# A change to a kernel

A Trainium2 kernel in raw Bass. Each change is traced through the code before it is run; then its result is given, and at the end why.

## The inputs

From the reference program:

~~~python
kernel_name = 'mk_audio_tower_d1_tok_audfeat512_r4_7a560d'
~~~

The reference program's inputs, by name, type and shape:

~~~text
x: float32 [8, 750, 128]
L0_tok_W: float32 [128, 640]
L0_tok_b: float32 [128]
L0_tok_gamma: float32 [128]
L0_tok_beta: float32 [128]
L0_attn_Wq: float32 [128, 128]
L0_attn_bq: float32 [128]
L0_attn_Wk: float32 [128, 128]
L0_attn_bk: float32 [128]
L0_ffn_pos_w: float32 [128, 1, 3]
L0_ffn_pos_b: float32 [128]
L0_ffn_qkv_w: float32 [384, 128]
L0_ffn_qkv_b: float32 [384]
L0_ffn_wo_w: float32 [128, 128]
L0_ffn_wo_b: float32 [128]
~~~

## The kernel

This version passes the check below. Parts that the changes do not touch are left out, as marked.

~~~python
from contextlib import ExitStack
import concourse.bass as bass
from concourse import mybir
P = 128
F32 = mybir.dt.float32
BF16 = mybir.dt.bfloat16
ALU = mybir.AluOpType
ACT = mybir.ActivationFunctionType
AX = mybir.AxisListType
S_AT = (15, 18, 21, 24, 27, 30)
MAX_AT = tuple(j + 2 for j in S_AT)
EXP_AT = tuple(j + 3 for j in S_AT)
P_AT = tuple(j + 4 for j in S_AT)
A_AT = tuple(j + 5 for j in S_AT)
Y_AT = A_AT[-1] + 2
FRONT = {(8, "F"): "h_rows0", (8, "G"): "h_rows1", (12, "F"): "xn_cols0", (12, "G"): "xn_cols1",
         (13, "F"): "q0", (13, "G"): "q1", (14, "F"): "k0", (14, "G"): "k1",
         (Y_AT + 2, "F"): "y_cols0", (Y_AT + 2, "G"): "y_cols1", (Y_AT + 5, "F"): "qh0", (Y_AT + 5, "G"): "qh1",
         (Y_AT + 6, "F"): "kh0", (Y_AT + 6, "G"): "kh1", (Y_AT + 7, "F"): "v0", (Y_AT + 7, "G"): "v1"}
for _t in range(6):
    FRONT |= {(S_AT[_t], "F"): f"S0.{_t}", (S_AT[_t], "G"): f"S1.{_t}",
              (P_AT[_t], "F"): f"P0.{_t}", (P_AT[_t], "G"): f"P1.{_t}", (A_AT[_t], "G"): f"A0.{_t}"}
END = {(53, "F"): "o_cols0", (53, "G"): "o_cols1", (54, "F"): "out0", (54, "G"): "out1"}
SLOT = {name: slot for (_, slot), name in (FRONT | END).items()}
FRONT_NO = {name: n for n, (_, name) in enumerate(sorted(FRONT.items()))}
END_NO = {name: n for n, (_, name) in enumerate(sorted(END.items()))}
FIRST, LAST_PERIOD = 8, 56
def audio_tower_kernel(nc: bass.Bass, x, tok_W, tok_b, tok_gamma, tok_beta, attn_Wq, attn_bq, attn_Wk, attn_bk,
                       pos_w, pos_b, qkv_w, qkv_b, wo_w, wo_b, out):
    B, T, C = x.shape
    TAPS = tok_W.shape[1] // C
    N = T - TAPS + 1
    H2 = N // 2
    NT = -(-N // P)
    NP = NT * P
    LAST = N - (NT - 1) * P
    XR = T // NT
    HEADS = 8
    D = C // HEADS
    DA = D + 1
    SCALE = float(C) ** -0.5
    EPS = 1e-5
    WEIGHT_LOADS = 16
    TPB = HEADS * NT
    BIG = float(2.0 ** 80)
    assert N == 2 * H2 and XR * NT == T and C == P and H2 <= 512 and NT == 6 and B % 2 == 0
    PAIRS = ((0, 0), (0, 1), (0, 2), (1, 0), (1, 1), (2, 0))
    RQ = len(PAIRS) * D
    NF, NE = len(FRONT), len(END)
    qk_parts = nc.dram_tensor("qk_parts", [B, 2, 3, C, NP], BF16, kind="Internal").ap()
    def front_no(fb, name):
        n = FRONT_NO[name]
        return n if isinstance(fb, int) and fb == 0 else (NF + NE) * fb - NE + n
    def end_no(b, name):
        before = 0 if isinstance(b, int) and b == B - 1 else NF
        return (NF + NE) * (b + 1) - NE + before + END_NO[name]
    with ExitStack() as ctx:
        def sb(name, shape, dt=F32):
            return ctx.enter_context(nc.sbuf_tensor(name, shape, dt))
        def sem(name):
            return ctx.enter_context(nc.semaphore(name))
        pair = [ctx.enter_context(nc.psum_tensor(f"pair{i}", [P, 2, 512], F32)) for i in range(4)]
        ident = sb("ident", [P, P])
        ident_bf = sb("ident_bf", [P, P], BF16)
# ... lines 65 to 79 left out
        q2b_s = sb("q2b_s", [P, 1])
        posw1 = sb("posw1", [P, 1])
        real = sb("real", [P, NT])
        neg_half = sb("neg_half", [P, NT])
        x_sb = sb("x_sb", [P, 2, NT, P])
        xT = sb("xT", [P, 2, T])
        hT = sb("hT", [P, B, NP])
        stats = sb("stats", [P, B, 2, 6])
        tok_mv = sb("tok_mv", [P, 2])
        tok_ve = sb("tok_ve", [P, 1])
        tok_rstd = sb("tok_rstd", [P, 1])
        bn_scale = sb("bn_scale", [P, 1])
        bn_tmp = sb("bn_tmp", [P, 1])
        bn_bias = sb("bn_bias", [P, 1])
        hb = sb("hb", [P, NP])
        h1 = sb("h1", [P, NT, P])
        h2 = sb("h2", [P, NT, P])
        ln_stats = sb("ln_stats", [P, NT, 6])
        ln_mv = sb("ln_mv", [P, NT, 2])
        ln_ve = sb("ln_ve", [P, NT])
        ln_pow = sb("ln_pow", [P, NT])
        ln_rstd = sb("ln_rstd", [P, NT])
        xn = sb("xn", [P, NT, P])
# ... lines 103 to 112 left out
        yn = sb("yn", [P, NT, P])
# ... lines 114 to 120 left out
        v_rows = sb("v_rows", [P, NT, P])
        v_aug = sb("v_aug", [P, B, NT, HEADS, DA])
        stack = sb("stack", [P, 2, 2, NP], BF16)
        top_a = sb("top_a", [P, 2, 8])
        top_b = sb("top_b", [P, 2, 8])
        rest = sb("rest", [P, 2, H2])
        shift = sb("shift", [P, 2, RQ + 1], BF16)
        pen = sb("pen", [P, 2, NP], BF16)
        wT = sb("wT", [P, 2, 2, 3 * P])
        o_raw = sb("o_raw", [P, B, NT, HEADS * DA])
        o_inv = sb("o_inv", [P, NT, HEADS])
        o_n = sb("o_n", [P, NT, HEADS, D])
        oT = sb("oT", [P, NP])
# ... lines 134 to 153 left out
        s_hb = sem("h_normalised")
        s_lst = sem("ln_stats_done")
        s_lmv = sem("ln_mv_done")
        s_lve = sem("ln_var_eps")
        s_lpow = sem("ln_power")
        s_lrs = sem("ln_rstd_done")
        s_xn = sem("xn_ready")
        s_yn = sem("yn_ready")
# ... lines 162 to 176 left out
        s_stack = [sem(f"stack{u}_loaded") for u in range(2)]
        s_sc = sem("scores_ready")
        s_ta = sem("top_a_found")
        s_rest = sem("rest_ready")
        s_tb = sem("top_b_found")
        s_shift = sem("shift_ready")
        s_ones = sem("row_of_ones")
        s_row = sem("shift_row")
        s_rowc = sem("shift_row_in_stack")
        s_pen = sem("penalty_ready")
        s_st = sem("masked_scoresT")
        s_wT = sem("weightsT_ready")
        s_pv = sem("head_output")
        s_o = sem("o_raw_ready")
        s_oinv = sem("o_inverse")
        s_on = sem("o_normalised")
        s_res = sem("result_ready")
        s_out = sem("result_stored")
        def halves(ap):
            return ap.rearrange("p (h n) -> p h n", h=2)
        def copied(eng, number):
            eng.wait_ge(s_drain, number + 1)
        def periods(eng_period, eng):
            for j in range(FIRST, TPB):
                eng_period(-1, j, front=0)
            for j in range(FIRST):
                eng_period(0, j, front=None)
            with eng.Fori(0, B - 1) as b:
                for j in range(FIRST, LAST_PERIOD):
                    eng_period(b, j, front=b + 1)
            for j in range(FIRST, LAST_PERIOD):
                eng_period(B - 1, j, front=None)
        def begun(b):
            return not (isinstance(b, int) and b < 0)
        def steps(b, j, lag):
            i = j - lag
            if isinstance(b, int) and (b < 0 or (b == 0 and i < 0) or (b == B - 1 and i >= TPB)):
                return None, None
            return i, b * TPB + i
        def job_at(b, j, slot, front):
            if front is not None and (j, slot) in FRONT:
                return FRONT[j, slot], front, front_no(front, FRONT[j, slot])
            if begun(b) and (j, slot) in END:
                return END[j, slot], b, end_no(b, END[j, slot])
            return None, None, None
        def job_bank(front, name):
            if isinstance(front, int):
                return pair[FRONT_NO[name] // 2 % 2][:, FRONT_NO[name] % 2, :], 4
            numbers = FRONT_NO if name in FRONT_NO else END_NO
            back = [numbers[name] - n for other, n in numbers.items() if SLOT[other] == SLOT[name] and n < numbers[name]]
            return pair[3][:, "FG".index(SLOT[name]), :], min(back, default=1)
        def values_from(h):
            return max(0, DA * (h + 1) - P)
        def apart(ins):
            return ins.wait_op(s_id0, 2, "sem-ge")
# ... lines 232 to 255 left out
            def store_parts(fb):
                for w in range(2):
                    sp.wait_ge(s_p1, 4 * fb + 2 * w + 2)
                    sp.dma_start(qk_parts[fb, w, 0], parts[:, w, 0, :]).then_inc(s_stored, 16)
                for w in range(2):
                    sp.wait_ge(s_p2, 2 * fb + w + 1)
                    sp.dma_start(qk_parts[fb, w, 1], parts[:, w, 1, :]).then_inc(s_stored, 16)
                for w in range(2):
                    sp.wait_ge(s_p3, 2 * fb + w + 1)
                    sp.dma_start(qk_parts[fb, w, 2], parts[:, w, 2, :]).then_inc(s_stored, 16)
# ... lines 266 to 280 left out
            def batch(b):
                for h in range(2, HEADS):
                    load_stack(b, h)
                if not isinstance(b, int):
                    store_parts(b + 1)
                    load_stack(b, HEADS)
                    load_stack(b, HEADS + 1)
                sp.wait_ge(s_res, 2 * b + 2)
                sp.dma_start(out[b, 0:(NT - 1) * P, :].rearrange("(t p) c -> p t c", p=P), res[:, 0:NT - 1, :]
                             ).then_inc(s_out, 16)
                sp.dma_start(out[b, (NT - 1) * P:N, :], res[0:LAST, NT - 1, :]).then_inc(s_out, 16)
# ... lines 292 to 301 left out
        def _(pool):
            nc.gpsimd.memset(ident[:], 0.0).then_inc(s_id0, 1)
            nc.gpsimd.memset(ident_bf[:], 0.0).then_inc(s_id0, 1)
            nc.gpsimd.memset(neg_big[:], 0.0).then_inc(s_id0, 1)
            pool.wait_ge(s_id0, 3)
            nc.gpsimd.affine_select(out=neg_big[:], in_=neg_big[:], compare_op=ALU.not_equal, fill=-BIG,
                                    base=0, pattern=[[-1, P]], channel_multiplier=1).then_inc(s_id, 1)
            nc.gpsimd.affine_select(out=ident[:], in_=ident[:], compare_op=ALU.not_equal, fill=1.0,
                                    base=0, pattern=[[-1, P]], channel_multiplier=1).then_inc(s_id, 1)
            nc.gpsimd.affine_select(out=ident_bf[:], in_=ident_bf[:], compare_op=ALU.not_equal, fill=1.0,
                                    base=0, pattern=[[-1, P]], channel_multiplier=1).then_inc(s_id, 1)
            nc.gpsimd.memset(shift[:], 0.0).then_inc(s_mem, 1)
            nc.gpsimd.memset(real[:], 1.0).then_inc(s_mem, 1)
            nc.gpsimd.memset(neg_half[:], -0.5).then_inc(s_mem, 1)
            nc.gpsimd.memset(hb[:, N:NP], 0.0).then_inc(s_mem, 1)
            nc.gpsimd.memset(qT[:, N:NP], 0.0).then_inc(s_mem, 1)
            nc.gpsimd.memset(prob[:, N:NP], 0.0).then_inc(s_mem, 1)
            nc.gpsimd.memset(yT[:, 0:1], 0.0).then_inc(s_mem, 1)
            nc.gpsimd.memset(y2T[:, N:NP], 0.0).then_inc(s_mem, 1)
            nc.gpsimd.memset(parts[:, :, :, N:NP], 0.0).then_inc(s_mem, 1)
            nc.gpsimd.memset(pen[:, :, N:NP], 1.0).then_inc(s_mem, 1)
            nc.gpsimd.memset(v_aug[:, :, :, :, D:DA], 1.0).then_inc(s_mem, 1)
            pool.wait_ge(s_mem, 11)
            nc.gpsimd.affine_select(out=real[:], in_=real[:], compare_op=ALU.is_ge, fill=0.0, base=N - 1,
                                    pattern=[[-P, NT]], channel_multiplier=-1).then_inc(s_mem, 1)
            pool.wait_ge(s_w, 16 * WEIGHT_LOADS)
            nc.gpsimd.tensor_scalar(bq_s[:], vec[:, 3:4], SCALE, None, ALU.mult).then_inc(s_small, 1)
            nc.gpsimd.tensor_scalar(q2b_s[:], qkvb[:, 0, :], SCALE, None, ALU.mult).then_inc(s_small, 1)
            nc.gpsimd.tensor_scalar(posw1[:], posw[:, 1:2], 1.0, None, ALU.add).then_inc(s_small, 1)
            pool.wait_ge(s_bagg, 2)
            nc.gpsimd.tensor_tensor(tok_rstd[:], tok_ve[:], neg_half[:, 0:1], ALU.pow).then_inc(s_bpow, 1)
            pool.wait_ge(s_mem, 12)
            pool.wait_ge(s_small, 3)
            def front_ops(j, fb):
                for ln, at in ((0, 10), (1, Y_AT)):
                    if j == at:
                        pool.wait_ge(s_lmv, NT * (2 * fb + ln + 1))
                        apart(nc.gpsimd.tensor_scalar(ln_ve[:], ln_mv[:, :, 1], EPS, None, ALU.add)).then_inc(s_lve, 1)
                        pool.wait_ge(s_lve, 2 * fb + ln + 1)
                        nc.gpsimd.tensor_tensor(ln_pow[:], ln_ve[:], neg_half[:], ALU.pow).then_inc(s_lpow, 1)
                        pool.wait_ge(s_lpow, 2 * fb + ln + 1)
                        nc.gpsimd.tensor_tensor(ln_rstd[:], ln_pow[:], real[:], ALU.mult).then_inc(s_lrs, 1)
                if j - 1 in A_AT:
                    t = A_AT.index(j - 1)
                    copied(pool, front_no(fb, f"A0.{t}"))
                    nc.gpsimd.tensor_tensor(h2[:, t, :], att[:], h1[:, t, :], ALU.add).then_inc(s_h2, 1)
                if j == Y_AT + 1:
                    pool.wait_ge(s_h2, NT * fb + NT)
                    for t in range(NT):
                        nc.gpsimd.tensor_tensor(hT[:, fb, P * t:P * (t + 1)], h2[:, t, :], wob_row[:], ALU.add
                                                ).then_inc(s_resid, 1)
                for w, name, at in ((0, "qh1", Y_AT + 6), (1, "kh1", Y_AT + 7)):
                    if j == at:
                        copied(pool, front_no(fb, name))
                        nc.gpsimd.tensor_tensor(rem[:, w, :], qf[:, w, :], parts[:, w, 0, 0:N], ALU.subtract
                                                ).then_inc(s_rem, 1)
                    if j == at + 1:
                        pool.wait_ge(s_rem, 2 * fb + w + 1)
                        pool.wait_ge(s_p2, 2 * fb + w + 1)
                        nc.gpsimd.tensor_tensor(parts[:, w, 2, 0:N], rem[:, w, :], parts[:, w, 1, 0:N], ALU.subtract
                                                ).then_inc(s_p3, 1)
                if j in (Y_AT + 8, Y_AT + 9):
                    f = j - Y_AT - 8
                    copied(pool, front_no(fb, "v1"))
                    for t in range(3 * f, 3 * f + 3):
                        nc.gpsimd.tensor_tensor(v_aug[:, fb, t, :, 0:D], v_rows[:, t, :].rearrange("p (h d) -> p h d", d=D),
                                                vb_row[:].rearrange("p (h d) -> p h d", d=D), ALU.add).then_inc(s_v, 1)
            def period(b, j, front):
                i, n = steps(b, j, 1)
                if i is not None:
                    s = i % 2
                    pool.wait_ge(s_ta, n + 1)
                    if not (isinstance(b, int) and b == 0 and i < 2):
                        pool.wait_ge(s_row, n - 1)
                    apart(nc.gpsimd.tensor_scalar(shift[:, s, RQ:RQ + 1], top_a[:, s, 0:1], -1.0, None, ALU.mult)
                          ).then_inc(s_shift, 1)
                if front is not None:
                    front_ops(j, front)
                if begun(b) and j in (55,):
                    copied(pool, end_no(b, "out1"))
                    pool.wait_ge(s_out, 32 * b + 16)
                    for f in range(2):
                        nc.gpsimd.tensor_tensor(res[:, 3 * f:3 * f + 3, :].rearrange("p t c -> p (t c)"),
                                                proj[:, 3 * f:3 * f + 3, :].rearrange("p t c -> p (t c)"),
                                                hT[:, b, 3 * P * f:3 * P * (f + 1)], ALU.add).then_inc(s_res, 1)
            periods(period, pool)
        @block.tensor
        def _(pe):
            def mm(o, l, r, start=True, stop=True):
                return nc.tensor.matmul(o, lhsT=l, rhs=r, start=start, stop=stop, skip_group_check=True)
            pe.wait_ge(s_w, 16 * WEIGHT_LOADS)
            pe.wait_ge(s_id, 3)
            for c in range(TAPS):
                last = nc.tensor.transpose(pair[0][:, c // 3, P * (c % 3):P * (c % 3 + 1)], W_rows[:, c, :], ident[:])
            last.then_inc(s_wt, 1)
            for j in range(3):
                nc.tensor.transpose(pair[1][:, 0, P * j:P * (j + 1)], qkv_rows[:, j, :], ident[:])
            nc.tensor.transpose(pair[1][:, 1, 0:P], wo_rows[:], ident[:]).then_inc(s_wt, 1)
            pe.wait_ge(s_wc, 4)
            def tok(p, first):
                for u in range(2):
# ... lines 403 to 405 left out
                    for t in range(NT):
                        last = nc.tensor.transpose(pair[u][:, t // 3, XR * (t % 3):XR * (t % 3 + 1)],
                                                   x_sb[0:XR, u, t, :], ident[0:XR, 0:XR])
                    last.then_inc(s_xps, 1)
                for u in range(2):
                    pe.wait_ge(s_xT, 2 * p + u + 1)
                    if not first:
                        pe.wait_ge(s_h, 2 * p + u - 1)
                    for f in range(2):
                        for c in range(TAPS):
                            last = mm(pair[2 + u][:, f, 0:H2], W_cols[:, c, :], xT[:, u, H2 * f + c:H2 * f + c + H2],
                                      c == 0, c == TAPS - 1)
                    last.then_inc(s_conv, 1)
            tok(0, True)
            with pe.Fori(1, B // 2) as p:
# ... lines 421 to 423 left out
            obank = pair[3][:, 1, 3 * P:4 * P]
            def turn(bank, blocks, src):
                for n, t in enumerate(blocks):
                    last = nc.tensor.transpose(bank[:, P * n:P * (n + 1)], src(t), ident[:])
                return last
            HALF = (range(0, 3), range(3, NT))
            def job(b, j, slot, front):
                name, fb, number = job_at(b, j, slot, front)
                if name is None:
                    return
                kind = name.split(".")[0][:-1]
                bank, back = job_bank(front, name)
                i, n = steps(b, j, 4)
                if slot == "G" and i is not None:
                    pe.wait_ge(s_o, n + 1)
                if name in ("q0", "S0.0", "out0") or kind == "A":
                    pe.wait_ge(s_drain, number)
                elif not isinstance(number, int) or number >= back:
                    pe.wait_ge(s_drain, number - back + 1)
                half = int(name.split(".")[0][-1])
                t = int(name.split(".")[1]) if "." in name else None
                tokens = slice(H2 * half, H2 * (half + 1))
                if kind == "h_rows":
                    pe.wait_ge(s_hb, fb + 1)
                    last = turn(bank, HALF[half], lambda t: hb[:, P * t:P * (t + 1)])
                elif kind == "xn_cols":
                    pe.wait_ge(s_xn, fb + 1)
                    last = turn(bank, HALF[half], lambda t: xn[:, t, :])
                elif kind == "q":
                    last = mm(bank[:, 0:H2], Wq_sb[:], xnT[:, tokens])
                elif kind == "k":
                    last = mm(bank[:, 0:H2], Wk_sb[:], xnT[:, tokens])
                elif kind == "S":
                    last = mm(bank[:, 0:H2], qT[:, P * t:P * (t + 1)], kT[:, tokens])
                elif kind == "P":
                    pe.wait_ge(s_prob, NT * fb + t + 1)
                    last = turn(bank, HALF[half], lambda j: prob[:, P * j:P * (j + 1)])
                elif kind == "A":
                    for k in range(NT):
                        last = mm(bank[:, 0:P], probT[:, k, :], xn[:, k, :], k == 0, k == NT - 1)
                elif kind == "y_cols":
                    pe.wait_ge(s_yn, fb + 1)
                    last = turn(bank, HALF[half], lambda t: yn[:, t, :])
                elif kind in ("qh", "kh"):
                    pe.wait_ge(s_y2, fb + 1)
                    last = mm(bank[:, 0:H2], qkv_cols[:, ("qh", "kh").index(kind), :], y2T[:, tokens])
                elif kind == "v":
                    for n, k in enumerate(HALF[half]):
                        last = mm(bank[:, P * n:P * (n + 1)], y2T[:, P * k:P * (k + 1)], qkv_cols[:, 2, :])
                elif kind == "o_cols":
                    pe.wait_ge(s_on, fb + 1)
                    last = turn(bank, HALF[half], lambda t: o_n[:, t, :, :].rearrange("p h d -> p (h d)"))
                elif kind == "out":
                    for n, k in enumerate(HALF[half]):
                        last = mm(bank[:, P * n:P * (n + 1)], oT[:, P * k:P * (k + 1)], wo_cols[:])
                last.then_inc(s_full, 1)
            def period(b, j, front):
                i, n = steps(b, j, 0)
                if i is not None:
                    s, u = i % 2, (i // NT) % 2
                    if i % NT == 0:
                        pe.wait_ge(s_stack[u], 96 * (b * (HEADS // 2) + i // (2 * NT) + 1))
                    if isinstance(b, int) and b == 0 and i == 0:
                        pe.wait_ge(s_ones, 1)
                        pe.wait_ge(s_drain, NF)
                    if not (isinstance(b, int) and b == 0 and i < 2):
                        pe.wait_ge(s_pen, n - 1)
                    for f in range(2):
                        last = mm(pair[s][:, f, 0:H2], stack[0:RQ, u, 0, P * (i % NT):P * (i % NT + 1)],
                                  stack[0:RQ, u, 1, H2 * f:H2 * (f + 1)])
                    last.then_inc(s_sc, 1)
                job(b, j, "F", front)
                i, n = steps(b, j, 2)
                if i is not None:
                    s, u = i % 2, (i // NT) % 2
                    pe.wait_ge(s_rowc, n + 1)
                    pe.wait_ge(s_pen, n + 1)
                    if not (isinstance(b, int) and b == 0 and i < 1):
                        pe.wait_ge(s_wT, n)
                    for f in range(2):
                        o = pair[2][:, f, :]
                        for k in range(3):
                            keys = slice(P * (3 * f + k), P * (3 * f + k + 1))
                            dst = o[:, P * k:P * (k + 1)]
                            mm(dst, stack[0:RQ + 1, u, 1, keys], stack[0:RQ + 1, u, 0, P * (i % NT):P * (i % NT + 1)],
                               True, False)
                            last = mm(dst, pen[:, s, keys], neg_big[:], False, True)
                    last.then_inc(s_st, 1)
                i, n = steps(b, j, 1)
                if i is not None:
                    pe.wait_ge(s_shift, n + 1)
                    pe.wait_ge(s_rest, n + 1)
                    mm(pair[i % 2][0:RQ + 1, 0, 3 * P:4 * P], shift[:, i % 2, :], ident_bf[:]).then_inc(s_row, 1)
                job(b, j, "G", front)
                i, n = steps(b, j, 3)
                if i is not None:
                    s, u = i % 2, (i // NT) % 2
                    if i % TPB == 0:
                        pe.wait_ge(s_v, NT * (b + i // TPB + 1))
                    pe.wait_ge(s_wT, n + 1)
                    if not (isinstance(b, int) and b == 0 and i < 1):
                        pe.wait_ge(s_o, n)
                    name, _, number = job_at(b, j - 1, "G", front)
                    if name is not None:
                        copied(pe, number)
                    first = values_from((i // NT) % HEADS)
                    for k in range(NT):
                        last = mm(obank, wT[:, s, k // 3, P * (k % 3):P * (k % 3 + 1)],
                                  v_aug[:, b + i // TPB, k, :, :].rearrange("p h d -> p (h d)")[:, first:first + P],
                                  k == 0, k == NT - 1)
                    last.then_inc(s_pv, 1)
            periods(period, pe)
        @block.scalar
        def _(act):
            act.wait_ge(s_wt, 2)
            nc.scalar.activation(W_cols[:, 0:3, :], pair[0][:, 0, 0:3 * P], ACT.Copy).then_inc(s_wc, 1)
            nc.scalar.activation(W_cols[:, 3:TAPS, :], pair[0][:, 1, 0:(TAPS - 3) * P], ACT.Copy).then_inc(s_wc, 1)
            nc.scalar.activation(qkv_cols[:], pair[1][:, 0, 0:3 * P], ACT.Copy).then_inc(s_wc, 1)
            nc.scalar.activation(wo_cols[:], pair[1][:, 1, 0:P], ACT.Copy).then_inc(s_wc, 1)
            def tok(p, first):
                for u in range(2):
                    act.wait_ge(s_xps, 2 * p + u + 1)
                    if not first:
                        act.wait_ge(s_conv, 2 * p + u - 1)
                    nc.scalar.activation(halves(xT[:, u, :]), pair[u][:, :, 0:T // 2], ACT.Copy).then_inc(s_xT, 1)
                for u in range(2):
                    act.wait_ge(s_conv, 2 * p + u + 1)
                    nc.scalar.activation(halves(hT[:, 2 * p + u, 0:N]), pair[2 + u][:, :, 0:H2], ACT.Relu,
                                         bias=vec[:, 0:1]).then_inc(s_h, 1)
            tok(0, True)
            with act.Fori(1, B // 2) as p:
                tok(p, False)
            act.wait_ge(s_bn, 1)
            act.wait_ge(s_small, 3)
            act.wait_ge(s_mem, 12)
            def copy_out(b, j, slot, front):
                name, fb, number = job_at(b, j, slot, front)
                if name is None:
                    return
                act.wait_ge(s_full, number + 1)
                bank, _ = job_bank(front, name)
                kind = name.split(".")[0][:-1]
                half = int(name.split(".")[0][-1])
                t = int(name.split(".")[1]) if "." in name else None
                tokens = slice(H2 * half, H2 * (half + 1))
                tiles = slice(3 * half, 3 * half + 3)
                width = 3 * P
                at = width * half
                wide, product = bank[:, 0:width], bank[:, 0:H2]
                if kind == "h_rows":
                    ins = nc.scalar.activation(h1[:, tiles, :], wide, ACT.Copy)
                elif kind == "xn_cols":
                    ins = nc.scalar.activation(xnT[:, at:at + width], wide, ACT.Copy)
                elif kind == "q":
                    ins = nc.scalar.activation(qT[:, tokens], product, ACT.Identity, bias=bq_s[:], scale=SCALE)
                elif kind == "k":
                    ins = nc.scalar.activation(kT[:, tokens], product, ACT.Identity, bias=vec[:, 4:5])
                elif kind == "S":
                    if half == 0 and not (isinstance(fb, int) and t == 0):
                        act.wait_ge(s_prob, NT * fb + t)
                    ins = nc.scalar.activation(att_sc[:, tokens], product, ACT.Copy)
                elif kind == "P":
                    ins = nc.scalar.activation(probT[:, tiles, :], wide, ACT.Copy)
                elif kind == "A":
                    act.wait_ge(s_rinv, NT * fb + t + 1)
                    if not (isinstance(fb, int) and t == 0):
                        act.wait_ge(s_h2, NT * fb + t)
                    ins = nc.scalar.activation(att[:], bank[:, 0:P], ACT.Copy, scale=row_inv[:, t % 2:t % 2 + 1])
                elif kind == "y_cols":
                    ins = nc.scalar.activation(yT[:, 1 + at:1 + at + width], wide, ACT.Copy)
                elif kind == "qh":
                    if half == 0 and not isinstance(fb, int):
                        act.wait_ge(s_stored, 96 * fb)
                    nc.scalar.activation(parts[:, 0, 0, tokens], product, ACT.Identity, bias=q2b_s[:], scale=SCALE
                                         ).then_inc(s_p1, 1)
                    ins = nc.scalar.activation(qf[:, 0, tokens], product, ACT.Identity, bias=q2b_s[:], scale=SCALE)
                elif kind == "kh":
                    nc.scalar.activation(parts[:, 1, 0, tokens], product, ACT.Identity, bias=qkvb[:, 1, :]
                                         ).then_inc(s_p1, 1)
                    ins = nc.scalar.activation(qf[:, 1, tokens], product, ACT.Identity, bias=qkvb[:, 1, :])
                elif kind == "v":
                    ins = nc.scalar.activation(v_rows[:, tiles, :], wide, ACT.Copy)
                elif kind == "o_cols":
                    ins = nc.scalar.activation(oT[:, at:at + width], wide, ACT.Copy)
                elif kind == "out":
                    ins = nc.scalar.activation(proj[:, tiles, :], wide, ACT.Copy)
                ins.then_inc(s_drain, 1)
            def period(b, j, front):
                if front is not None and j == FIRST:
                    nc.scalar.activation(hb[:, 0:N], hT[:, front, 0:N], ACT.Identity, bias=bn_bias[:],
                                         scale=bn_scale[:]).then_inc(s_hb, 1)
                i, n = steps(b, j, 2)
                if i is not None:
                    act.wait_ge(s_row, n + 1)
                    nc.scalar.activation(stack[RQ:RQ + 1, (i // NT) % 2, 0, P * (i % NT):P * (i % NT + 1)],
                                         pair[i % 2][RQ:RQ + 1, 0, 3 * P:4 * P], ACT.Copy).then_inc(s_rowc, 1)
                i, n = steps(b, j, 2)
                if i is not None:
                    s = i % 2
                    act.wait_ge(s_tb, n + 1)
                    if not (isinstance(b, int) and b == 0 and i < 2):
                        act.wait_ge(s_st, n - 1)
                    nc.scalar.activation(halves(pen[:, s, 0:N]), pair[s][:, :, 0:H2], ACT.Relu,
                                         bias=top_b[:, s, 7:8], scale=-1.0).then_inc(s_pen, 1)
                copy_out(b, j - 1, "F", front)
                i, n = steps(b, j, 3)
                if i is not None:
                    act.wait_ge(s_st, n + 1)
                    if not (isinstance(b, int) and b == 0 and i < 2):
                        act.wait_ge(s_pv, n - 1)
                    nc.scalar.activation(wT[:, i % 2], pair[2][:, :, 0:3 * P], ACT.Exp).then_inc(s_wT, 1)
                i, n = steps(b, j, 4)
                if i is not None:
                    h = (i // NT) % HEADS
                    at = 3 * P + DA * h - values_from(h)
                    act.wait_ge(s_pv, n + 1)
                    nc.scalar.activation(o_raw[:, b + i // TPB, i % NT, DA * h:DA * (h + 1)],
                                         pair[3][:, 1, at:at + DA], ACT.Copy).then_inc(s_o, 1)
                copy_out(b, j - 1, "G", front)
                if front is not None and j in EXP_AT:
                    t = EXP_AT.index(j)
                    act.wait_ge(s_nmax, NT * front + t + 1)
                    if not (isinstance(front, int) and t == 0):
                        act.wait_ge(s_rinv, NT * front + t)
                    nc.scalar.activation(prob[:, 0:N], att_sc[:], ACT.Exp, bias=neg_max[:],
                                         accum_out=row_sum[:]).then_inc(s_prob, 1)
                if front is not None and j == Y_AT + 3:
                    copied(act, front_no(front, "y_cols1"))
                    nc.scalar.activation(y2a[:], yT[:, 1:N + 1], ACT.Identity, bias=vec[:, 5:6],
                                         scale=posw1[:]).then_inc(s_y2a, 1)
            periods(period, act)
        @block.vector
        def _(dve):
            nc.vector.memset(stack[RQ:RQ + 1, :, 1, :], 1.0).then_inc(s_ones, 1)
            with dve.Fori(0, B // 2) as p:
                for u in range(2):
                    dve.wait_ge(s_h, 2 * p + u + 1)
                    for f in range(2):
                        nc.vector.bn_stats(stats[:, 2 * p + u, f, :], hT[:, 2 * p + u, H2 * f:H2 * (f + 1)]
                                           ).then_inc(s_bst, 1)
            dve.wait_ge(s_bst, 2 * B)
            nc.vector.bn_aggr(tok_mv[:], stats[:].rearrange("p b f s -> p (b f s)")).then_inc(s_bagg, 1)
            dve.wait_ge(s_bagg, 1)
            nc.vector.tensor_scalar(tok_ve[:], tok_mv[:, 1:2], EPS, None, ALU.add).then_inc(s_bagg, 1)
            dve.wait_ge(s_bpow, 1)
            dve.wait_ge(s_w, 16 * WEIGHT_LOADS)
            nc.vector.tensor_tensor(bn_scale[:], tok_rstd[:], vec[:, 1:2], ALU.mult).then_inc(s_bagg, 1)
            dve.wait_ge(s_bagg, 3)
            nc.vector.tensor_tensor(bn_tmp[:], tok_mv[:, 0:1], bn_scale[:], ALU.mult).then_inc(s_bagg, 1)
            dve.wait_ge(s_bagg, 4)
            nc.vector.tensor_tensor(bn_bias[:], vec[:, 2:3], bn_tmp[:], ALU.subtract).then_inc(s_bn, 1)
            dve.wait_ge(s_small, 3)
            def front_ops(j, slot, fb):
                at = j, slot
                for ln, src, dst, stats_at, mv_at, out_at, done in (
                        (0, h1, xn, {(9, "b"): (0, 1, 2), (10, "a"): (3, 4, 5)}, {(10, "b"): range(NT)}, 11, s_xn),
                        (1, h2, yn, {(A_AT[t] + 2, "a"): (t,) for t in range(NT)},
                         {(A_AT[t] + 2, "b"): (t,) for t in range(NT)}, Y_AT + 1, s_yn)):
                    for t in stats_at.get(at, ()):
                        if ln == 0:
                            if t in (0, 3):
                                copied(dve, front_no(fb, f"h_rows{t // 3}"))
                        else:
                            dve.wait_ge(s_h2, NT * fb + t + 1)
                        nc.vector.bn_stats(ln_stats[:, t, :], src[:, t, :]).then_inc(s_lst, 1)
                    for t in mv_at.get(at, ()):
                        dve.wait_ge(s_lst, NT * (2 * fb + ln) + t + 1)
                        apart(nc.vector.bn_aggr(ln_mv[:, t, :], ln_stats[:, t, :])).then_inc(s_lmv, 1)
                    if j == out_at:
                        if slot == "a":
                            dve.wait_ge(s_lmv, NT * (2 * fb + ln + 1))
                            dve.wait_ge(s_lrs, 2 * fb + ln + 1)
                        for t in range(3 * (slot == "b"), 3 * (slot == "b") + 3):
                            last = nc.vector.tensor_scalar(dst[:, t, :], src[:, t, :], ln_mv[:, t, 0:1],
                                                           ln_rstd[:, t:t + 1], ALU.subtract, ALU.mult)
                        if slot == "b":
                            last.then_inc(done, 1)
                if slot == "a" and j in MAX_AT:
                    t = MAX_AT.index(j)
                    copied(dve, front_no(fb, f"S1.{t}"))
                    nc.vector.tensor_reduce(neg_max[:], att_sc[:], AX.X, ALU.max, negate=True).then_inc(s_nmax, 1)
                if slot == "a" and j - 1 in EXP_AT:
                    t = EXP_AT.index(j - 1)
                    dve.wait_ge(s_prob, NT * fb + t + 1)
                    nc.vector.reciprocal(row_inv[:, t % 2:t % 2 + 1], row_sum[:]).then_inc(s_rinv, 1)
                if at == (Y_AT + 4, "a"):
                    dve.wait_ge(s_y2a, fb + 1)
                    nc.vector.scalar_tensor_tensor(y2b[:], yT[:, 0:N], posw[:, 0:1], y2a[:], ALU.mult, ALU.add
                                                   ).then_inc(s_y2b, 1)
                if at == (Y_AT + 4, "b"):
                    dve.wait_ge(s_y2b, fb + 1)
                    nc.vector.scalar_tensor_tensor(y2T[:, 0:N], yT[:, 2:N + 2], posw[:, 2:3], y2b[:],
                                                   ALU.mult, ALU.add).then_inc(s_y2, 1)
                for w, at_w in ((0, (Y_AT + 7, "a")), (1, (Y_AT + 8, "a"))):
                    if at == at_w:
                        dve.wait_ge(s_rem, 2 * fb + w + 1)
                        if w == 0 and not isinstance(fb, int):
                            dve.wait_ge(s_stored, 96 * fb)
                        nc.vector.tensor_copy(parts[:, w, 1, 0:N], rem[:, w, :]).then_inc(s_p2, 1)
            def period(b, j, front):
                i, n = steps(b, j, 1)
                started = not (isinstance(b, int) and b == 0 and i is not None and i < 2)
                if i is not None:
                    s = i % 2
                    scores = pair[s][:, :, 0:H2]
                    dve.wait_ge(s_sc, n + 1)
                    if started:
                        dve.wait_ge(s_shift, n - 1)
                    apart(nc.vector.max(top_a[:, s, :], scores)).then_inc(s_ta, 1)
                if front is not None:
                    front_ops(j, "a", front)
                if begun(b) and j == 52:
                    dve.wait_ge(s_o, (b + 1) * TPB)
                    nc.vector.reciprocal(o_inv[:].rearrange("p t h -> p (t h)"),
                                         o_raw[:, b].rearrange("p t (h d) -> p (t h) d", d=DA)[:, :, D]
                                         ).then_inc(s_oinv, 1)
                if i is not None:
                    dve.wait_ge(s_ta, n + 1)
                    apart(nc.vector.match_replace(rest[:], top_a[:, s, :], scores, -3.0e38)).then_inc(s_rest, 1)
                if front is not None:
                    front_ops(j, "b", front)
                if begun(b) and j == 52:
                    dve.wait_ge(s_oinv, b + 1)
                    nc.vector.tensor_tensor(o_n[:].rearrange("p t h d -> p (t h) d"),
                                            o_raw[:, b].rearrange("p t (h d) -> p (t h) d", d=DA)[:, :, 0:D],
                                            o_inv[:].rearrange("p t h -> p (t h)").unsqueeze(2).broadcast_to(
                                                [P, NT * HEADS, D]), ALU.mult).then_inc(s_on, 1)
                if i is not None:
                    dve.wait_ge(s_rest, n + 1)
                    if started:
                        dve.wait_ge(s_pen, n - 1)
                    apart(nc.vector.max(top_b[:, s, :], rest[:])).then_inc(s_tb, 1)
            periods(period, dve)
_INS = ['x', 'L0_tok_W', 'L0_tok_b', 'L0_tok_gamma', 'L0_tok_beta', 'L0_attn_Wq', 'L0_attn_bq', 'L0_attn_Wk',
        'L0_attn_bk', 'L0_ffn_pos_w', 'L0_ffn_pos_b', 'L0_ffn_qkv_w', 'L0_ffn_qkv_b', 'L0_ffn_wo_w', 'L0_ffn_wo_b']
_OUTS = [((8, 746, 128), 'float32')]
def kernel(**inputs):
# ... lines 761 to 766 left out
    for name in _INS:
        a = _np.ascontiguousarray(inputs[name])
        arrays[f"in_{name}_dram"] = a
        args.append(nc.dram_tensor(f"in_{name}_dram", a.shape, _mybir.dt.from_np(a.dtype), kind="ExternalInput").ap())
    for i, (shape, dtype) in enumerate(_OUTS):
        dt = _mybir.dt.from_np(_np.dtype(dtype))
        args.append(nc.dram_tensor(f"out_{i}_dram", shape, dt, kind="ExternalOutput").ap())
# ... lines 774 to 778 left out
~~~

## The check

Each version is built for the chip and then run in the instruction-level simulator with its race detector on. The run must end, and the outputs must be finite and agree with the reference within bounds. A version can fail by a data race, a semaphore race, a deadlock, NaN or inf, wrong values, a read of memory that it has not written, or a refusal by the build. The simulator fills memory that was never written with NaN and refuses most reads of bytes that still belong to an earlier tile. The race detector takes semaphore waits and drains, with what follows from them, as order. Queue order serves between TensorE's matmuls and transposes, except in the row-tile case below; on another engine it does not order a compute instruction's write after an earlier compute instruction's read, whatever the distance. It also counts as data races, when nothing orders them, two engines on one PSUM bank and 32-partition quadrant, reads included; two matmuls from different row tiles of one tiling mode into one bank and quadrant; and two Pool instructions in which different Q7 cores both read or both write the same 16 partitions, the cores being counted from each operand's start partition. A wait on an engine's compute instruction covers its earlier compute instructions. Most reads of SBUF or PSUM bytes last written under another tensor's name are refused, padding included.

## Change 1, to the kernel above

~~~diff
--- before.py
+++ after.py
@@ -46,6 +46,7 @@
     assert N == 2 * H2 and XR * NT == T and C == P and H2 <= 512 and NT == 6 and B % 2 == 0
     PAIRS = ((0, 0), (0, 1), (0, 2), (1, 0), (1, 1), (2, 0))
     RQ = len(PAIRS) * D
+    HB_AT = 2
     NF, NE = len(FRONT), len(END)
     qk_parts = nc.dram_tensor("qk_parts", [B, 2, 3, C, NP], BF16, kind="Internal").ap()
     def front_no(fb, name):
@@ -83,7 +84,7 @@
         neg_half = sb("neg_half", [P, NT])
         x_sb = sb("x_sb", [P, 2, NT, P])
         xT = sb("xT", [P, 2, T])
-        hT = sb("hT", [P, B, NP])
+        hT = sb("hT", [P, B + 1, NP])
         stats = sb("stats", [P, B, 2, 6])
         tok_mv = sb("tok_mv", [P, 2])
         tok_ve = sb("tok_ve", [P, 1])
@@ -124,7 +125,7 @@
         top_a = sb("top_a", [P, 2, 8])
         top_b = sb("top_b", [P, 2, 8])
         rest = sb("rest", [P, 2, H2])
-        shift = sb("shift", [P, 2, RQ + 1], BF16)
+        shift = sb("shift", [P, 2, RQ + 2], BF16)
         pen = sb("pen", [P, 2, NP], BF16)
         wT = sb("wT", [P, 2, 2, 3 * P])
         o_raw = sb("o_raw", [P, B, NT, HEADS * DA])
@@ -180,7 +181,8 @@
         s_rest = sem("rest_ready")
         s_tb = sem("top_b_found")
         s_shift = sem("shift_ready")
-        s_ones = sem("row_of_ones")
+        s_ones = sem("constant_rows_set")
+        s_shift1 = sem("shift_part1")
         s_row = sem("shift_row")
         s_rowc = sem("shift_row_in_stack")
         s_pen = sem("penalty_ready")
@@ -341,11 +343,18 @@
                         nc.gpsimd.tensor_tensor(ln_pow[:], ln_ve[:], neg_half[:], ALU.pow).then_inc(s_lpow, 1)
                         pool.wait_ge(s_lpow, 2 * fb + ln + 1)
                         nc.gpsimd.tensor_tensor(ln_rstd[:], ln_pow[:], real[:], ALU.mult).then_inc(s_lrs, 1)
+                for ln, at, src, dst, done in ((0, 11, h1, xn, s_xn), (1, Y_AT + 1, h2, yn, s_yn)):
+                    if j == at:
+                        pool.wait_ge(s_lrs, 2 * fb + ln + 1)
+                        for t in range(NT):
+                            apart(nc.gpsimd.tensor_scalar(dst[:, t, :], src[:, t, :], ln_mv[:, t, 0:1],
+                                                          ln_rstd[:, t:t + 1], ALU.subtract, ALU.mult)
+                                  ).then_inc(done, 1)
                 if j - 1 in A_AT:
                     t = A_AT.index(j - 1)
                     copied(pool, front_no(fb, f"A0.{t}"))
                     nc.gpsimd.tensor_tensor(h2[:, t, :], att[:], h1[:, t, :], ALU.add).then_inc(s_h2, 1)
-                if j == Y_AT + 1:
+                if j == Y_AT + 3:
                     pool.wait_ge(s_h2, NT * fb + NT)
                     for t in range(NT):
                         nc.gpsimd.tensor_tensor(hT[:, fb, P * t:P * (t + 1)], h2[:, t, :], wob_row[:], ALU.add
@@ -373,10 +382,18 @@
                     pool.wait_ge(s_ta, n + 1)
                     if not (isinstance(b, int) and b == 0 and i < 2):
                         pool.wait_ge(s_row, n - 1)
-                    apart(nc.gpsimd.tensor_scalar(shift[:, s, RQ:RQ + 1], top_a[:, s, 0:1], -1.0, None, ALU.mult)
-                          ).then_inc(s_shift, 1)
+                    apart(nc.gpsimd.tensor_copy(shift[:, s, RQ:RQ + 1], top_a[:, s, 0:1])).then_inc(s_shift1, 1)
+                    pool.wait_ge(s_shift1, n + 1)
+                    nc.gpsimd.tensor_tensor(shift[:, s, RQ + 1:RQ + 2], top_a[:, s, 0:1], shift[:, s, RQ:RQ + 1],
+                                            ALU.subtract).then_inc(s_shift, 1)
                 if front is not None:
                     front_ops(j, front)
+                if begun(b) and j == 52:
+                    pool.wait_ge(s_oinv, b + 1)
+                    nc.gpsimd.tensor_tensor(o_n[:].rearrange("p t h d -> p (t h) d"),
+                                            o_raw[:, b].rearrange("p t (h d) -> p (t h) d", d=DA)[:, :, 0:D],
+                                            o_inv[:].rearrange("p t h -> p (t h)").unsqueeze(2).broadcast_to(
+                                                [P, NT * HEADS, D]), ALU.mult).then_inc(s_on, 1)
                 if begun(b) and j in (55,):
                     copied(pool, end_no(b, "out1"))
                     pool.wait_ge(s_out, 32 * b + 16)
@@ -447,7 +464,7 @@
                     pe.wait_ge(s_hb, fb + 1)
                     last = turn(bank, HALF[half], lambda t: hb[:, P * t:P * (t + 1)])
                 elif kind == "xn_cols":
-                    pe.wait_ge(s_xn, fb + 1)
+                    pe.wait_ge(s_xn, NT * fb + 3 * half + 3)
                     last = turn(bank, HALF[half], lambda t: xn[:, t, :])
                 elif kind == "q":
                     last = mm(bank[:, 0:H2], Wq_sb[:], xnT[:, tokens])
@@ -462,7 +479,7 @@
                     for k in range(NT):
                         last = mm(bank[:, 0:P], probT[:, k, :], xn[:, k, :], k == 0, k == NT - 1)
                 elif kind == "y_cols":
-                    pe.wait_ge(s_yn, fb + 1)
+                    pe.wait_ge(s_yn, NT * fb + 3 * half + 3)
                     last = turn(bank, HALF[half], lambda t: yn[:, t, :])
                 elif kind in ("qh", "kh"):
                     pe.wait_ge(s_y2, fb + 1)
@@ -484,7 +501,7 @@
                     if i % NT == 0:
                         pe.wait_ge(s_stack[u], 96 * (b * (HEADS // 2) + i // (2 * NT) + 1))
                     if isinstance(b, int) and b == 0 and i == 0:
-                        pe.wait_ge(s_ones, 1)
+                        pe.wait_ge(s_ones, 2)
                         pe.wait_ge(s_drain, NF)
                     if not (isinstance(b, int) and b == 0 and i < 2):
                         pe.wait_ge(s_pen, n - 1)
@@ -505,7 +522,7 @@
                         for k in range(3):
                             keys = slice(P * (3 * f + k), P * (3 * f + k + 1))
                             dst = o[:, P * k:P * (k + 1)]
-                            mm(dst, stack[0:RQ + 1, u, 1, keys], stack[0:RQ + 1, u, 0, P * (i % NT):P * (i % NT + 1)],
+                            mm(dst, stack[0:RQ + 2, u, 1, keys], stack[0:RQ + 2, u, 0, P * (i % NT):P * (i % NT + 1)],
                                True, False)
                             last = mm(dst, pen[:, s, keys], neg_big[:], False, True)
                     last.then_inc(s_st, 1)
@@ -513,7 +530,7 @@
                 if i is not None:
                     pe.wait_ge(s_shift, n + 1)
                     pe.wait_ge(s_rest, n + 1)
-                    mm(pair[i % 2][0:RQ + 1, 0, 3 * P:4 * P], shift[:, i % 2, :], ident_bf[:]).then_inc(s_row, 1)
+                    mm(pair[i % 2][0:RQ + 2, 0, 3 * P:4 * P], shift[:, i % 2, :], ident_bf[:]).then_inc(s_row, 1)
                 job(b, j, "G", front)
                 i, n = steps(b, j, 3)
                 if i is not None:
@@ -556,6 +573,7 @@
             act.wait_ge(s_bn, 1)
             act.wait_ge(s_small, 3)
             act.wait_ge(s_mem, 12)
+            act.wait_ge(s_ones, 2)
             def copy_out(b, j, slot, front):
                 name, fb, number = job_at(b, j, slot, front)
                 if name is None:
@@ -609,14 +627,11 @@
                     ins = nc.scalar.activation(proj[:, tiles, :], wide, ACT.Copy)
                 ins.then_inc(s_drain, 1)
             def period(b, j, front):
-                if front is not None and j == FIRST:
-                    nc.scalar.activation(hb[:, 0:N], hT[:, front, 0:N], ACT.Identity, bias=bn_bias[:],
-                                         scale=bn_scale[:]).then_inc(s_hb, 1)
                 i, n = steps(b, j, 2)
                 if i is not None:
                     act.wait_ge(s_row, n + 1)
-                    nc.scalar.activation(stack[RQ:RQ + 1, (i // NT) % 2, 0, P * (i % NT):P * (i % NT + 1)],
-                                         pair[i % 2][RQ:RQ + 1, 0, 3 * P:4 * P], ACT.Copy).then_inc(s_rowc, 1)
+                    nc.scalar.activation(stack[RQ:RQ + 2, (i // NT) % 2, 0, P * (i % NT):P * (i % NT + 1)],
+                                         pair[i % 2][RQ:RQ + 2, 0, 3 * P:4 * P], ACT.Copy).then_inc(s_rowc, 1)
                 i, n = steps(b, j, 2)
                 if i is not None:
                     s = i % 2
@@ -640,6 +655,11 @@
                     nc.scalar.activation(o_raw[:, b + i // TPB, i % NT, DA * h:DA * (h + 1)],
                                          pair[3][:, 1, at:at + DA], ACT.Copy).then_inc(s_o, 1)
                 copy_out(b, j - 1, "G", front)
+                if (begun(b) and j % TPB == HB_AT) or (isinstance(front, int) and j == FIRST):
+                    fb = front if isinstance(front, int) else b + 1 + j // TPB
+                    if not isinstance(b, int) or j < TPB:
+                        nc.scalar.activation(hb[:, 0:N], hT[:, fb, 0:N], ACT.Identity, bias=bn_bias[:],
+                                             scale=bn_scale[:]).then_inc(s_hb, 1)
                 if front is not None and j in EXP_AT:
                     t = EXP_AT.index(j)
                     act.wait_ge(s_nmax, NT * front + t + 1)
@@ -654,7 +674,8 @@
             periods(period, act)
         @block.vector
         def _(dve):
-            nc.vector.memset(stack[RQ:RQ + 1, :, 1, :], 1.0).then_inc(s_ones, 1)
+            nc.vector.memset(stack[RQ:RQ + 2, :, 1, :], -1.0).then_inc(s_ones, 1)
+            nc.vector.memset(hT[:, B, 0:N], 0.0).then_inc(s_ones, 1)
             with dve.Fori(0, B // 2) as p:
                 for u in range(2):
                     dve.wait_ge(s_h, 2 * p + u + 1)
@@ -675,10 +696,10 @@
             dve.wait_ge(s_small, 3)
             def front_ops(j, slot, fb):
                 at = j, slot
-                for ln, src, dst, stats_at, mv_at, out_at, done in (
-                        (0, h1, xn, {(9, "b"): (0, 1, 2), (10, "a"): (3, 4, 5)}, {(10, "b"): range(NT)}, 11, s_xn),
-                        (1, h2, yn, {(A_AT[t] + 2, "a"): (t,) for t in range(NT)},
-                         {(A_AT[t] + 2, "b"): (t,) for t in range(NT)}, Y_AT + 1, s_yn)):
+                for ln, src, stats_at, mv_at in (
+                        (0, h1, {(9, "b"): (0, 1, 2), (10, "a"): (3, 4, 5)}, {(10, "b"): range(NT)}),
+                        (1, h2, {(A_AT[t] + 2, "a"): (t,) for t in range(NT)},
+                         {(A_AT[t] + 2, "b"): (t,) for t in range(NT)})):
                     for t in stats_at.get(at, ()):
                         if ln == 0:
                             if t in (0, 3):
@@ -689,15 +710,6 @@
                     for t in mv_at.get(at, ()):
                         dve.wait_ge(s_lst, NT * (2 * fb + ln) + t + 1)
                         apart(nc.vector.bn_aggr(ln_mv[:, t, :], ln_stats[:, t, :])).then_inc(s_lmv, 1)
-                    if j == out_at:
-                        if slot == "a":
-                            dve.wait_ge(s_lmv, NT * (2 * fb + ln + 1))
-                            dve.wait_ge(s_lrs, 2 * fb + ln + 1)
-                        for t in range(3 * (slot == "b"), 3 * (slot == "b") + 3):
-                            last = nc.vector.tensor_scalar(dst[:, t, :], src[:, t, :], ln_mv[:, t, 0:1],
-                                                           ln_rstd[:, t:t + 1], ALU.subtract, ALU.mult)
-                        if slot == "b":
-                            last.then_inc(done, 1)
                 if slot == "a" and j in MAX_AT:
                     t = MAX_AT.index(j)
                     copied(dve, front_no(fb, f"S1.{t}"))
@@ -714,7 +726,7 @@
                     dve.wait_ge(s_y2b, fb + 1)
                     nc.vector.scalar_tensor_tensor(y2T[:, 0:N], yT[:, 2:N + 2], posw[:, 2:3], y2b[:],
                                                    ALU.mult, ALU.add).then_inc(s_y2, 1)
-                for w, at_w in ((0, (Y_AT + 7, "a")), (1, (Y_AT + 8, "a"))):
+                for w, at_w in ((0, (Y_AT + 7, "b")), (1, (Y_AT + 8, "b"))):
                     if at == at_w:
                         dve.wait_ge(s_rem, 2 * fb + w + 1)
                         if w == 0 and not isinstance(fb, int):
@@ -742,12 +754,6 @@
                     apart(nc.vector.match_replace(rest[:], top_a[:, s, :], scores, -3.0e38)).then_inc(s_rest, 1)
                 if front is not None:
                     front_ops(j, "b", front)
-                if begun(b) and j == 52:
-                    dve.wait_ge(s_oinv, b + 1)
-                    nc.vector.tensor_tensor(o_n[:].rearrange("p t h d -> p (t h) d"),
-                                            o_raw[:, b].rearrange("p t (h d) -> p (t h) d", d=DA)[:, :, 0:D],
-                                            o_inv[:].rearrange("p t h -> p (t h)").unsqueeze(2).broadcast_to(
-                                                [P, NT * HEADS, D]), ALU.mult).then_inc(s_on, 1)
                 if i is not None:
                     dve.wait_ge(s_rest, n + 1)
                     if started:
~~~

### Trace

1. Hunks in order.
 - `HB_AT = 2`.
 - `hT` grows from B to B+1 slots.
 - `shift` grows from RQ+1 to RQ+2 columns.
 - `s_ones` is renamed inside and now counts two; `s_shift1` is new.
 - Pool `front_ops` gains the xn and yn normalisation, one increment of `s_xn`/`s_yn` per tile; the `hT` residual moves from Y_AT+1 to Y_AT+3.
 - Pool `period` splits the shift into a bf16 head and a remainder; `o_n` moves to Pool at j == 52.
 - PE: new counts on `s_xn`, `s_yn`, `s_ones`; K becomes RQ+2 for the masked scores, M becomes RQ+2 for the shift row.
 - ACT: waits `s_ones` 2, moves the `hb` write, copies two rows into `stack`.
 - DVE: memsets two rows to -1.0 and `hT[:, B, 0:N]` to 0, drops xn/yn and `o_n`, and moves the parts copies to slot "b".

2. Constants. D = 16, RQ = 96, NT = 6, TPB = 48, N = 746, NP = 768, B = 8, Y_AT = 37. Growth is 3072 bytes for `hT` and 4 for `shift`; with buffers left out, the total cannot be formed.

3. Do the two shift rows give the same mathematics? Pool writes t1 = bf16(top) in column 96 and top - t1 in column 97. PE transposes them to partitions 96 and 97. The stationary operand `stack[0:98, u, 1, keys]` holds -1.0 there, giving -t1 - (top - t1) = -top. A per-query shift also cancels in the division by the summed ones column. Values stand.

4. Is column 97 written before its read, and is t1 visible? `memset(shift[:], 0.0)` covers all 98 columns, and Pool waits `s_mem` 12 before the periods. The copy increments `s_shift1`; `pool.wait_ge(s_shift1, n + 1)` precedes the subtraction. For n = 0 the value is 1, for n = 383 it is 384. The write of slot s waits `s_row` n-1, so the matmul of n-2 has finished. PE waits `s_shift`, raised by the later instruction. DVE reuses `top_a[s]` only after `s_shift` n-1, covering both Pool reads.

5. Legality at partitions 96:98. The stack memset starts at 96 with two partitions. The ACT copy reads PSUM partitions 96:98, columns 384:512, and writes the same partitions of `stack`. The row matmul has M = 98, still four quadrants as with 97, and 128 fp32 columns in one bank. Its waits on `s_shift` and `s_rest` remain, and ACT still waits `s_row` before copying and `s_tb` before the penalty read. No new bank pairing arises. PE waits `s_ones` 2 before the first task and `s_rowc` n+1 before the masked product, so both constant and copied rows exist. `load_stack` is left out, so its row range is not judged.

6. The `hb` schedule by hand. Prologue b = -1, j = 8, front = 0: `fb = 0`, `s_hb` = 1. Then b = 0, j = 2, front None: `fb = 1`, `s_hb` = 2. In the Fori only j = 50 satisfies `j % TPB == HB_AT`, with `fb = b + 2`; b = 0 gives 2 and b = 6 gives 8. The tail b = 7 at j = 50 is stopped by `j < TPB`. PE asks `s_hb >= fb + 1`, which is 2 in Fori trip 0 and 8 in trip 6; both are already reached.

7. Does fb = 8 read unwritten or outside memory? `hT` has slots 0..8; DVE writes `hT[:, B, 0:N]`, and ACT waits `s_ones` 2. The resulting `hb` is finite and has no reader. Is `hb` overwritten under PE? For b = 0, j = 2, ACT has long waited `s_full` of `h_rows0/1` for front 0. In trip b those copies are at j = 9, before j = 50. Ordered.

8. xn on Pool. At j = 10 Pool waited `s_lmv` NT*(2*fb+1); DVE's bn_aggr follows its `copied` wait on the h_rows, so `h1` from ACT is ordered transitively. `pool.wait_ge(s_lrs, 2 * fb + ln + 1)` covers `ln_rstd`. Six increments against PE's NT*fb + 3 and + 6: for fb = 0 these are 3 and 6, for fb = 7 they are 45 and 48. The counts are consistent for yn too. Both scalar pointers and data are fp32 in SBUF, so Pool touches no PSUM.

9. Did removing DVE's block drop an order? It held waits `s_lmv` and `s_lrs`. Question: may DVE overwrite `ln_mv` or `ln_stats` for ln = 1 under Pool's xn read? At (22, "a") DVE waits `s_h2` NT*fb+1; that Pool add follows the xn operations, and Pool had waited `s_lmv`. Closed. For the next front, DVE's `s_rem` wait covers the yn reads at j = 38.

10. Overwrites on Pool, where queue order does not help. `ln_rstd` for ln = 1 is written after the `s_lmv` wait at 37, reached through DVE's `s_h2` wait, which covers the xn reads. The next front's `ln_rstd` and `h2` follow `copied` waits on qh1, whose PE job follows y_cols, which waited all six `s_yn`. `xn` is rewritten only after Pool waited all A0.t drains. `yn` follows the same qh1 chain. ACT rewrites `h1` after y_cols' `s_full`, which follows `s_yn` and therefore the h2 additions.

11. The residual at j = 40: `h2` is complete by `s_h2`; writes to `hT[:, fb]` precede rem at 43, whose `s_rem` wait covers them before res at 55 and before new `h2` writes.

12. `o_n` on Pool: `s_oinv` b+1 comes from a DVE reciprocal after `s_o` (b+1)*48, so ACT's `o_raw` is included. `o_inv` is rewritten a batch later, after many DVE waits on `s_shift` raised behind this read. The old `o_n` was read by PE before out1, and Pool waited out1 at 55. Operands are SBUF fp32 over all 128 partitions with a repeated source only.

13. Can the waits lock? At j = 44 Pool waits `s_p2`, raised in DVE 44 "b", which needs `s_ta` of that period and `s_rem` from Pool 43. At 45 DVE needs rem from Pool 44. Pool's shift comes before `front_ops`, so the DVE scan is not starved. At 52 DVE issues `top_a` before the reciprocal, and `s_o` 48 comes from ACT period 51. At 11 and 38 the only waits in Pool's `front_ops` are for its own earlier work, `s_lrs` and the `s_id0` of `apart`. No cycle.

14. Forecast: no fault was met. The riskiest new access is Pool's read of `ln_mv` and `h1` during xn, against DVE's later aggregation. DVE's `dve.wait_ge(s_h2, NT * fb + t + 1)` closes it. The extra `hT` slot is closed by `act.wait_ge(s_ones, 2)`. The version should pass.

Verdict before the run: it passes the check (chance of passing: 90 in 100).

### Result

The version passed the check.

## Why change 1 passed

A near version read memory that it had not written, or went out of bounds:

~~~text
RuntimeError: Attempt to read data for sbuf tensor hT (id: 29) accessed memory that's uninitialized
~~~

From that version to this one:

~~~diff
--- before.py
+++ after.py
@@ -182,5 +182,5 @@
         s_tb = sem("top_b_found")
         s_shift = sem("shift_ready")
-        s_ones = sem("rows_of_minus_one")
+        s_ones = sem("constant_rows_set")
         s_shift1 = sem("shift_part1")
         s_row = sem("shift_row")
@@ -502,5 +502,5 @@
                         pe.wait_ge(s_stack[u], 96 * (b * (HEADS // 2) + i // (2 * NT) + 1))
                     if isinstance(b, int) and b == 0 and i == 0:
-                        pe.wait_ge(s_ones, 1)
+                        pe.wait_ge(s_ones, 2)
                         pe.wait_ge(s_drain, NF)
                     if not (isinstance(b, int) and b == 0 and i < 2):
@@ -574,4 +574,5 @@
             act.wait_ge(s_small, 3)
             act.wait_ge(s_mem, 12)
+            act.wait_ge(s_ones, 2)
             def copy_out(b, j, slot, front):
                 name, fb, number = job_at(b, j, slot, front)
@@ -675,4 +676,5 @@
         def _(dve):
             nc.vector.memset(stack[RQ:RQ + 2, :, 1, :], -1.0).then_inc(s_ones, 1)
+            nc.vector.memset(hT[:, B, 0:N], 0.0).then_inc(s_ones, 1)
             with dve.Fori(0, B // 2) as p:
                 for u in range(2):
~~~

The weakest place is the new early `hb` write. `fb = front if isinstance(front, int) else b + 1 + j // TPB` looks one batch ahead. In the `Fori` it fires only at j = 50. Its last trip, b = 6, gives fb = 6 + 1 + 1 = 8, a batch that does not exist with B = 8. The activation then reads `hT[:, 8, 0:N]`. The larger shape `[P, B + 1, NP]` makes that address legal but puts no data there, since ACT's copy of the convolution and Pool's residual add write only slots 0 to 7.

The near version had the same look-ahead but lacked `nc.vector.memset(hT[:, B, 0:N], 0.0).then_inc(s_ones, 1)`, and its run stopped with an uninitialised read of `hT`. The message names no slot; slot 8 is the one that this differing line fills. The memset covers exactly the 746 columns that are read, and `act.wait_ge(s_ones, 2)` puts it before any such read.

The dummy `hb` does no harm. In the last batch `front` is None, so no `h_rows` job transposes it, and `j < TPB` stops a further look-ahead at j = 50. The deciding rule is the stated check: no read of memory never written. The indices come from the code. The simulator's pass says nothing about a run on the chip, which is not run.

The trace in hindsight. The forecast was right. Step 6 derived the indices, and step 7 decided the case by asking about slot 8 and naming both the memset and ACT's wait on it. Step 14 ranked the `ln_mv` read as riskier, yet named the `hT` slot as well.

Step 3 is false in "giving -t1 - (top - t1) = -top". `shift` is BF16, so the second column is rounded too, and the row gives -(t1 + bf16(top - t1)). The conclusion survives, because the same shift on every key of a query cancels in the division.

The pass settles the values and the new waits in the simulator. Step 2 could not form the space total and step 5 left the rows of `load_stack` unjudged; both lines are left out.

To carry over. When work for the next batch is moved earlier inside a loop, compute its index on the last trip. If a spare slot absorbs the overrun, find the line that writes the columns read and the wait that orders it first.
